# A change to a kernel

A Trainium2 kernel in raw Bass. Each change is traced through the code before it is run; then its result is given, and at the end why.

## The inputs

The reference program's inputs, by name, type and shape:

~~~text
x: float32 [6250, 48]
src: int32 [206250]
dst: int32 [206250]
edge_attr_40: float32 [206250, 40]
edge_weight: float32 [206250]
node_type_119: int32 [6250]
node_vec: float32 [6250]
L1_gnn_W1: float32 [48, 40]
L1_gnn_b1: float32 [48]
L1_gnn_W2: float32 [48, 48]
L1_gnn_b2: float32 [48]
L1_gnn_emb: float32 [119, 32]
L1_gnn_adaptW: float32 [32, 32]
L1_gnn_gamma: float32 [48]
L1_gnn_beta: float32 [48]
~~~

## The kernel

This version passes the check below. Parts that the changes do not touch are left out, as marked.

~~~python
from collections import namedtuple
from contextlib import ExitStack, contextmanager
import concourse.bass as bass
from concourse import mybir
F32 = mybir.dt.float32
F16 = mybir.dt.float16
BF16 = mybir.dt.bfloat16
I32 = mybir.dt.int32
ALU = mybir.AluOpType
ACT = mybir.ActivationFunctionType
AX = mybir.AxisListType
P = 128
# ... lines 13 to 33 left out
S = 7
R = CLASSES * S
# ... lines 36 to 39 left out
CAP = 256
CLEAR = 192
CLEAR_EDGE = 128
EARLY = 96
ECOLS = EARLY * R // P
COLS = (CAP - EARLY) * R // P
ROW_SHARE = float(-(-65536 // S))
EARLY_FROM = NT - NB - 4
SPARE = NB * CAP
PERM = SPARE + NT * P
EX = EM + 3 * C // 2
TW = C + EM + 1
WX = C + EM
WW = WX + 3
AT = (0, WW, WW + WX)
PHASES = tuple((a, min(a + 3, HS)) for a in range(0, HS, 3))
NPH = len(PHASES)
MAGIC = 0x5F3759DF
ROUND = 12582912.0
OR = 3
DEEP = 2048
Programs = namedtuple("Programs", "sync gpsimd tensor scalar vector")
def bc_mid(ap, n):
    return ap.unsqueeze(1).broadcast_to([ap.shape[0], n, ap.shape[1]])
def bc_last(ap, n):
    return ap.unsqueeze(2).broadcast_to([ap.shape[0], ap.shape[1], n])
def wait_apart(e, sem, value, passed):
    e.wait_ge(sem, value)
    e.sem_inc(passed, 1)
def over_tiles(e, n, slots, *steps):
    steps = [(step, lag, begin[0] if begin else 0) for step, lag, *begin in steps]
    first = slots + n % slots + (slots if max(lag for _, lag, _ in steps) > n % slots else 0)
    assert all(lag <= first - slots for _, lag, _ in steps)
    late = [lag + begin for _, lag, begin in steps if begin]
    def unrolled(times):
        for t in times:
            for step, lag, begin in steps:
                if begin <= t - lag < n:
                    step(*divmod(t - lag, slots))
    def looped(a, b, with_late):
        with e.Fori(a, b) as turn:
            for k in range(slots):
                for step, lag, begin in steps:
                    if with_late or not begin:
                        ahead, s = divmod(n % slots + k - lag, slots)
                        step(turn + ahead if ahead else turn, s)
    a, b = first // slots, n // slots
    unrolled(range(first))
    if late:
        until, again = (min(late) - n % slots) // slots, -(-(max(late) - n % slots) // slots)
        looped(a, until, False)
        unrolled(range(until * slots + n % slots, again * slots + n % slots))
        looped(again, b, True)
    else:
        looped(a, b, False)
    unrolled(range(n, n + max(lag for _, lag, _ in steps)))
def since(i, s, n):
    return not isinstance(i, int) or U * i + s >= n
def is_last(i, s):
    return isinstance(i, int) and U * i + s == NT - 1
def build(nc, x, src, dst, edge_attr, edge_weight, node_type, node_vec, W1T, b1, W2T, b2,
          emb, embT, adaptWT, gamma, beta, out):
    table0 = nc.dram_tensor("table0", (NODE_ROWS + P, EX), F32).ap()
    type_rows = nc.dram_tensor("type_rows", (NEL, 2 * EM), F32).ap()
    dst_row = nc.dram_tensor("dst_row", (K, P), BF16).ap()
    dst_pid = nc.dram_tensor("dst_pid", (P, K), I32).ap()
    src_pid = nc.dram_tensor("src_pid", (P, K), I32).ap()
    weights = nc.dram_tensor("weights", (P, K), F32).ap()
    queries = nc.dram_tensor("queries", (P, NP2 * EM), F32).ap()
    far_rows = nc.dram_tensor("far_rows", (NODE_ROWS, TW), F32).ap()
    slots = nc.dram_tensor("slots", (PERM * R, RC), BF16).ap()
    perm = slots.rearrange("(r j) c -> r (j c)", j=R)
    ctx = ExitStack()
    with ctx:
        def sb(name, shape, dt=F32, to=ctx):
            return to.enter_context(nc.sbuf_tensor(name, shape, dt))
        def ps(name, shape, dt=F32, to=ctx):
            return to.enter_context(nc.psum_tensor(name, shape, dt))
        def sem(name, to=ctx):
            return to.enter_context(nc.semaphore(name))
# ... lines 120 to 126 stand in the diff
        before16 = sb("before16", [P, P], BF16)
        lowered = sb("lowered", [P, P], BF16)
        ones16 = sb("ones16", [P, P], BF16)
        number = sb("number", [P, P, G], BF16)
        key16 = sb("key16", [P, K], BF16)
        bkt16 = sb("bkt16", [P, K], BF16)
        w16 = sb("w16", [P, K], BF16)
        base = sb("base", [P, NP2, C])
        dinv = sb("dinv", [P, NP2])
        nv = sb("nv", [P, NP2])
        fixed = sb("fixed", [P, NP2, 3, EM + 1], BF16)
        rstart_t = sb("rstart_t", [NB + 1, NT])
        delta_t = sb("delta_t", [NB + 1, NT])
        rstart16 = sb("rstart16", [P, NB], BF16)
        near = sb("near", [P, 1], I32)
        gidx = sb("gidx", [P, U, G], I32)
        w1 = sb("w1", [2 * RA, 2 * C])
        w2 = sb("w2", [2 * C + 1, 2 * C])
        b1c = sb("b1c", [2 * C, 1])
        gam = sb("gam", [P, C])
        bet = sb("bet", [P, C])
        agg = sb("agg", [P, NP2, MW])
        PART = -(-NP2 // 4)
        PARTS = [(a, min(a + PART, NP2)) for a in range(0, NP2, PART)]
        def in_waves(*stages):
            for wave in range(len(PARTS) + len(stages) - 1):
                for j, stage in enumerate(stages):
                    if stage and 0 <= wave - j < len(PARTS):
                        stage(wave - j, *PARTS[wave - j])
        WB = -(-K // P)
        with ExitStack() as ph:
            pid_i = sb("pid_i", [P, K], I32, ph)
            lo16 = sb("lo16", [P, K], BF16, ph)
            hi16 = sb("hi16", [P, K], BF16, ph)
            src_i = sb("src_i", [P, K], I32, ph)
            src_f = sb("src_f", [P, K], F32, ph)
            twice = sb("twice", [P, K], F32, ph)
            low_i = sb("low_i", [P, K], I32, ph)
            dst_i = sb("dst_i", [P, K], I32, ph)
            dst_f = sb("dst_f", [P, K], F32, ph)
            chunk = sb("chunk", [P, K], F32, ph)
            place = sb("place", [P, K], F32, ph)
            b_f = sb("b_f", [P, K], F32, ph)
            xin = sb("xin", [P, NP2, C], F32, ph)
            z_i = sb("z_i", [P, NP2], I32, ph)
            embt = sb("embt", [EM, NEL], F32, ph)
            adt = sb("adt", [EM, EM], F32, ph)
            trow = sb("trow", [NEL, 2 * EM], F32, ph)
            tile_no = sb("tile_no", [P, NT], F32, ph)
            oh_lo = sb("oh_lo", [P, OR, P, G], BF16, ph)
            oh_hi = sb("oh_hi", [P, OR, HB, G], BF16, ph)
            by_col = sb("by_col", [P, OR, G, HB], BF16, ph)
            band = sb("band", [P, 2 * NT], BF16, ph)
            zeros = sb("zeros", [P, (CAP - CLEAR) * ROW // P], BF16, ph)
            zero16 = sb("zero16", [P, 512], BF16, ph)
            tab = sb("tab", [P, NP2, EM + EX], F32, ph)
            xs = sb("xs", [P, NP2, C], F32, ph)
            deg1 = sb("deg1", [P, NP2], F32, ph)
            half = sb("half", [P, NP2], F32, ph)
            near_1 = sb("near_1", [P, NP2], F32, ph)
            rows_i = sb("rows_i", [P, NB], I32, ph)
            rows_f = sb("rows_f", [P, NB], F32, ph)
            rows16 = sb("rows16", [P, NB], BF16, ph)
            goes_on = sb("goes_on", [P, NB], F32, ph)
            run_r = sb("run_r", [P, NB], F32, ph)
            edges_f = sb("edges_f", [P, NB], F32, ph)
            first_b = sb("first_b", [P, NB], F32, ph)
            spare_g = sb("spare_g", [P, 1], F32, ph)
            at_row = sb("at_row", [P, NB + 1], F32, ph)
            rstart = sb("rstart", [P, NB + 1], F32, ph)
            delta = sb("delta", [P, NB + 1], F32, ph)
            bad = sb("bad", [P, 1], F32, ph)
            bad16 = sb("bad16", [P, 1], BF16, ph)
            over16 = sb("over16", [P, 1], BF16, ph)
            since_due = sb("since_due", [P, NB], F32, ph)
            short = sb("short", [P, NB], F32, ph)
            shorts = sb("shorts", [P, 1], F32, ph)
            ok = sb("ok", [P, 4], F32, ph)
            qps = ps("qps", [NEL, EM], F32, ph)
            deg = ps("deg", [P, 512], F32, ph)
# ... lines 207 to 224 left out
            with nc.Block() as block:
# ... lines 226 to 266 left out
                    e.wait_ge(types_in, 64)
                    e.wait_ge(tready, 1)
                    e.dma_start(type_rows, trow[:, :]).then_inc(tstored, 16)
                    e.wait_ge(chunked, 1)
                    e.activation(chunk[:, :], dst_f[:, :], ACT.Copy, scale=1.0 / H, bias=(SHIFT + 0.5 - H / 2) / H
                                 ).then_inc(a_own, 1)
                    e.wait_ge(a_own, 1)
                    e.activation(chunk[:, :], chunk[:, :], ACT.Copy, bias=ROUND).then_inc(a_own, 1)
                    e.wait_ge(a_own, 2)
                    e.activation(chunk[:, :], chunk[:, :], ACT.Copy, bias=-ROUND).then_inc(a_own, 1)
                    e.wait_ge(a_own, 3)
                    e.activation(place[:, :], chunk[:, :], ACT.Copy, scale=2.0, bias=float(SHIFT)).then_inc(chunked, 1)
                    def lay(i, s):
                        t = U * i + s
                        e.wait_ge(oh_ready, 2 * (t + 1))
                        if since(i, s, OR):
                            e.wait_ge(oh_used, t - OR + 2)
                        e.activation(by_col[:, s % OR], oh_hi[:, s % OR].rearrange("p b g -> p g b"), ACT.Copy
                                     ).then_inc(laid, 1)
                    over_tiles(e, NT, U, (lay, 0))
                    def high_part(k, a, b):
                        e.wait_ge(xready, k + 1)
                        if k == 0:
                            e.wait_ge(types_got, 16 * NP2)
                        e.activation(parts[:, a:b, 0:C], xs[:, a:b, :], ACT.Copy).then_inc(highs, 1)
                    def middle_part(k, a, b):
                        e.wait_ge(rested, k + 1)
                        e.activation(parts[:, a:b, C:2 * C], xs[:, a:b, :], ACT.Copy).then_inc(mids, 1)
                    in_waves(high_part, middle_part)
                    for k, to in enumerate((rstart_t, delta_t)):
                        e.wait_ge(rows_turned, k + 1)
                        e.activation(to[:, :], turned_f[:, k, 0:NT], ACT.Copy)
                @block.tensor
                def _(e):
                    e.wait_ge(types_in, 64)
                    e.matmul(qps[:, :], embt[:, :], adt[:, :], start=True, stop=True).then_inc(qready, 1)
                    e.wait_ge(keyed, 4)
                    e.matmul(deg[:, :], zero16[:, 0:P], zero16[:, :], start=True, stop=False,
                             skip_group_check=True)
                    e.matmul(tot_bank[:, :], zero16[:, 0:P], zero16[:, :], start=True, stop=False,
                             skip_group_check=True).then_inc(oh_used, 1)
                    def count(i, s):
                        t = U * i + s
                        e.wait_ge(laid, t + 1)
                        for g in range(G):
                            e.matmul(deg[:, 0:NP2], oh_lo[:, s % OR, :, g], by_col[:, s % OR, g, 0:NP2],
                                     start=False, stop=False, skip_group_check=True)
                        by_class = by_col[:, s % OR].rearrange("p (k q) b -> p k q b", q=CC)
                        for q in range(CC):
                            mm = e.matmul(tot[0:NT], band[:, bass.ds(NT - 1 - t, NT)], by_class[:, :, q, :],
                                          start=False, stop=False, skip_group_check=True)
                        mm.then_inc(oh_used, 1)
                    over_tiles(e, NT, U, (count, 0))
                    e.matmul(deg[:, :], zero16[:, 0:P], zero16[:, :], start=False, stop=True,
                             skip_group_check=True)
                    e.matmul(tot_bank[:, :], zero16[:, 0:P], zero16[:, :], start=False, stop=True,
                             skip_group_check=True).then_inc(counted, 1)
                    e.wait_ge(rows_ok, 1)
                    e.matmul(cum[0:NT], before16[0:NT, 0:NT], rows16[0:NT, :], start=True, stop=True)
                    e.matmul(all_rows, ones16[0:NT, :], rows16[0:NT, :], start=True, stop=True).then_inc(cum_ok, 1)
                    e.wait_ge(rows_set, 1)
                    for k, of in enumerate((rstart, delta)):
                        e.transpose(turned_f[:, k, 0:NT], of[0:NT, :], ident[0:NT, 0:NT]).then_inc(rows_turned, 1)
                    e.wait_ge(bad_ok, 2)
                    e.matmul(faults[:, :], ones16[:, :], bad16[:, :], start=True, stop=False)
                    e.matmul(faults[:, :], ones16[0:NT, :], over16[0:NT, :], start=False, stop=True
                             ).then_inc(fault_ok, 1)
                @block.gpsimd
                def _(e):
                    own = [0]
                    def done(ins):
                        ins.then_inc(g_own, 1)
                        own[0] += 1
                        e.wait_ge(g_own, own[0])
                    e.iota(iota_f[:, :], [[1, P]], base=0, channel_multiplier=0,
                           allow_small_or_imprecise_dtypes=True).then_inc(io, 1)
                    e.iota(iota_p[:, :], [[0, 1]], base=0, channel_multiplier=1,
                           allow_small_or_imprecise_dtypes=True).then_inc(io, 1)
                    e.memset(zeros[:, :], 0.0).then_inc(blank, 1)
                    e.iota(tile_no[:, :], [[1, NT]], base=0, channel_multiplier=0,
# ... lines 347 to 353 stand in the diff
                    e.iota(spare_g[:, :], [[0, 1]], base=SPARE, channel_multiplier=P,
                           allow_small_or_imprecise_dtypes=True).then_inc(io, 1)
                    e.iota(since_due[:, 0:1], [[0, 1]], base=-(EARLY_FROM + NB - 3), channel_multiplier=1,
                           allow_small_or_imprecise_dtypes=True).then_inc(io, 1)
                    e.iota(since_due[:, 1:NB], [[-1, NB - 1]], base=-(EARLY_FROM - 2), channel_multiplier=1,
                           allow_small_or_imprecise_dtypes=True).then_inc(io, 1)
                    e.wait_ge(io, 8)
                    e.wait_ge(chunked, 2)
                    done(e.tensor_tensor(place[:, :], place[:, :], dst_f[:, :], ALU.add))
                    e.tensor_copy(dst_i[:, :], place[:, :]).then_inc(dst_done, 1)
                    by_tile = "p (t g) -> p t g"
                    done(e.tensor_tensor(b_f[:, :].rearrange(by_tile, g=G), chunk[:, :].rearrange(by_tile, g=G),
                                         bc_last(tile_no[:, :], G), ALU.subtract))
                    e.nop().then_inc(dst_done, 1)
                    e.wait_ge(types_in, 64)
                    e.wait_ge(tstored, 16)
                    for h in range(NP2):
                        e.indirect_dma_start(out=tab[:, h, 0:2 * EM], out_offset=None, in_=type_rows,
                                             in_offset=bass.IndirectOffsetOnAxis(ap=z_i[:, h:h + 1], axis=0)
                                             ).then_inc(types_got, 16)
                    e.wait_ge(types_got, 16 * NP2)
                @block.vector
                def _(e):
                    steps = [0]
                    def done(ins):
                        ins.then_inc(v, 1)
                        steps[0] += 1
                        e.wait_ge(v, steps[0])
                    e.memset(w1[:, :], 0.0).then_inc(wz, 1)
                    e.memset(w2[:, :], 0.0).then_inc(wz, 1)
                    e.memset(zero16[:, :], 0.0).then_inc(keyed, 1)
                    e.memset(ones16[:, :], 1.0).then_inc(keyed, 1)
                    done(e.memset(band[:, :], 0.0))
                    e.memset(band[:, NT - 1:NT], 1.0).then_inc(keyed, 1)
                    e.wait_ge(io, 1)
                    e.tensor_copy(number[:, :, :], bc_last(iota_f[:, :], G)).then_inc(keyed, 1)
                    e.wait_ge(src_in, 16)
                    e.tensor_copy(src_f[:, :], src_i[:, :])
                    done(e.tensor_scalar(twice[:, :], src_i[:, :], SHIFT + 0.5 - H / 2, 1.0 / H, ALU.add, ALU.mult))
                    done(e.tensor_scalar(twice[:, :], twice[:, :], ROUND, None, ALU.add))
                    done(e.tensor_scalar(twice[:, :], twice[:, :], -ROUND, 2.0, ALU.add, ALU.mult))
                    done(e.scalar_tensor_tensor(pid_i[:, :], twice[:, :], float(SHIFT), src_f[:, :], ALU.add, ALU.add))
                    e.tensor_scalar(src_i[:, :], pid_i[:, :], 7, None, ALU.logical_shift_right).then_inc(mapped, 1)
                    e.tensor_scalar(low_i[:, :], pid_i[:, :], P - 1, None, ALU.bitwise_and).then_inc(mapped, 1)
                    e.tensor_copy(gidx[:, :, :], pid_i[:, 0:U * G].rearrange("p (s g) -> p s g", g=G))
                    e.wait_ge(mapped, 2)
                    e.tensor_copy(hi16[:, :], src_i[:, :]).then_inc(mapped, 1)
                    e.tensor_copy(lo16[:, :], low_i[:, :]).then_inc(mapped, 1)
                    e.wait_ge(mapped, 4)
                    e.wait_ge(keyed, 4)
                    def onehots(i, s):
                        t = U * i + s
                        if since(i, s, OR):
                            e.wait_ge(oh_used, t - OR + 2)
                        e.tensor_tensor(oh_hi[:, s % OR], number[:, 0:HB, :],
                                        bc_mid(hi16[:, bass.ds(t * G, G)], HB),
                                        ALU.is_equal).then_inc(oh_ready, 1)
                        e.tensor_tensor(oh_lo[:, s % OR], number[:, :, :], bc_mid(lo16[:, bass.ds(t * G, G)], P),
                                        ALU.is_equal).then_inc(oh_ready, 1)
                    over_tiles(e, NT, U, (onehots, 0))
                    e.memset(goes_on[:, :], 1.0).then_inc(keyed, 1)
                    e.wait_ge(keyed, 5)
                    e.wait_ge(io, 2)
                    done(e.tensor_scalar(ident[:, :], iota_f[:, :], iota_p[:, 0:1], None, ALU.is_equal))
                    e.tensor_copy(ident16[:, :], ident[:, :])
                    e.tensor_scalar(ident_r[:, :], ident[:, :], float(S), None, ALU.mult)
                    done(e.tensor_scalar(before16[:, :], iota_f[:, :], iota_p[:, 0:1], None, ALU.is_gt))
                    e.scalar_tensor_tensor(lowered[:, :], ident[:, :], -float(DEEP), before16[:, :], ALU.mult,
                                           ALU.add)
                    e.wait_ge(dst_done, 2)
                    done(e.scalar_tensor_tensor(b_f[:, :], b_f[:, :], -1.0, b_f[:, :], ALU.add, ALU.mult))
                    done(e.tensor_reduce(bad[:, :], b_f[:, :], AX.X, ALU.add))
                    done(e.tensor_scalar(bad16[:, :], bad[:, :], 0.0, None, ALU.is_gt))
                    e.nop().then_inc(bad_ok, 1)
                    e.wait_ge(counted, 1)
                    done(e.tensor_scalar(deg1[:, :], deg[:, 0:NP2], 1.0, None, ALU.add))
                    e.tensor_scalar(half[:, :], deg1[:, :], -0.5, None, ALU.mult)
                    done(e.tensor_scalar(near_1[:, :].bitcast(I32), deg1[:, :].bitcast(I32), 1, None,
                                         ALU.logical_shift_right))
                    done(e.tensor_scalar(dinv[:, :].bitcast(I32), near_1[:, :].bitcast(I32), -1.0, float(MAGIC),
# ... lines 434 to 453 left out
                    def rows_16(k, a, b):
                        if k == 0:
                            done(e.tensor_scalar(n_rows, edges_f[0:NT, :], float(S - 1), ROW_SHARE, ALU.add, ALU.mult))
# ... lines 457 to 498 left out
        x1 = base
        scattered = [sem(f"scattered{s}") for s in range(2)]
        weights_out = sem("weights_out")
        def tile_programs(ph):
# ... lines 503 to 510 left out
            oh_r = sb("oh_r", [P, G, S, P], BF16, ph)
            spot = sb("spot", [P, 2, G], F32, ph)
# ... lines 513 to 547 left out
            (sx, ohd, ohb, oht, ohr, summed, taken, halved, chain, normed, win_h, win_r, win_m, win_l, win_ok,
             hidden, hid_sb, ranked, placed, routing, rows_ok, picked, got_ok, gated, own, gate_used,
             val_ok, high, rested, mid, split_ok, stepped, group_rows, ones_ok) = (
                sem(n) for n in ("sx", "ohd", "ohb", "oht", "ohr", "summed_f", "taken", "halved", "chain",
                                     "normed", "win_h", "win_r", "win_m", "win_l", "win_ok", "hidden", "hid_sb",
                                     "ranked", "placed", "routing", "rows_ok_f", "picked",
# ... lines 554 to 562 left out
            room = oh_r[:, :, :, :].rearrange("p c j q -> p (c j q)").bitcast(F32)
# ... lines 564 to 627 left out
            def gpsimd(e, go_on):
                def gather(i, s):
# ... lines 630 to 633 left out
                    if since(i, s, U):
                        wait_apart(e, index_in[s], 16 * i, passed)
# ... lines 636 to 639 left out
                def scatter(i, s):
                    t = U * i + s
                    e.wait_ge(sx, t + 1)
                    wait_apart(e, rows_ok, 2 * NPH * (t + 1), passed)
# ... lines 644 to 649 left out
            def tensor(e, go_on):
# ... lines 651 to 714 left out
                def routes(m):
                    def step(i, s):
# ... lines 717 to 719 left out
                        for phase, (a, b) in enumerate(PHASES):
                            n = NPH * (2 * t + m) + phase
                            if since(i, s, 1) or m or phase >= 2:
                                e.wait_ge(rows_ok, n - 1)
                            for j in range(a, b):
                                k, slot_of = divmod(HS * m + j, S)
                                for c in range(CC * k, CC * (k + 1)):
                                    mm = e.matmul(route[:, (NPH * m + phase) % 2, RC * (j - a):RC * (j - a + 1)],
                                                  oh_r[:, c, slot_of, :], parts[:, s % 2, c, :],
                                                  start=(c == CC * k), stop=(c == CC * k + CC - 1))
                            mm.then_inc(routing, 1)
# ... lines 731 to 775 left out
            def scalar(e, go_on):
# ... lines 777 to 785 left out
                def put_routed(m, first, last):
                    def step(i, s):
# ... lines 788 to 790 left out
                        for phase in range(first, last):
                            a, b = PHASES[phase]
                            e.wait_ge(routing, NPH * (2 * t + m) + phase + 1)
                            e.activation(routed[:, s % 2, RC * (HS * m + a):RC * (HS * m + b)],
                                         route[:, (NPH * m + phase) % 2, 0:RC * (b - a)], ACT.Copy
# ... lines 796 to 804 left out
                def window_high(i, s):
# ... lines 806 to 810 left out
                    if since(i, s, U):
                        wait_apart(e, picked, 4 * (k - 2), passed)
# ... lines 813 to 836 left out
                def put_got(m):
                    def step(i, s):
# ... lines 839 to 845 left out
                        if since(i, s, 2):
                            e.wait_ge(routing, 2 * NPH * (U * i + s - 1))
# ... lines 848 to 885 left out
                e.dma_start(q_s, queries.rearrange("p (h c) -> p h c", c=EM)).then_inc(all_at, 16)
                e.wait_ge(w_turned, 1)
                for half in range(-(-WB // 8)):
                    n = min(8, WB - 8 * half)
                    full = n if K >= P * (8 * half + n) else n - 1
                    if full:
                        e.activation(w_t[:, 8 * half:8 * half + full, :].rearrange("p b q -> p (b q)"),
                                     turned[:, half, 0:P * full], ACT.Copy).then_inc(a_own, 1)
                    if full < n:
                        e.activation(w_t[0:K % P, 8 * half + full, :],
                                     turned[0:K % P, half, P * full:P * n], ACT.Copy).then_inc(a_own, 1)
                e.wait_ge(a_own, W_PUT)
                if K >= P:
                    e.dma_start(dst_row[0:K // P * P, :].rearrange("(b q) c -> q b c", q=P),
                                w_t[:, 0:K // P, :]).then_inc(w_out, 16)
                if K % P:
                    e.dma_start(dst_row[K // P * P:K, :], w_t[0:K % P, K // P, :]).then_inc(w_out, 16)
                count = [W_PUT]
                def own(ins):
                    ins.then_inc(a_own, 1)
                    count[0] += 1
                    e.wait_ge(a_own, count[0])
                e.wait_ge(all_at, 64)
                own(e.activation(turn, dist, ACT.Copy, scale=1.0 / (2 * CUTOFF)))
                own(e.activation(turn, turn, ACT.Copy, bias=ROUND))
                own(e.activation(turn, turn, ACT.Copy, bias=-ROUND))
                e.wait_ge(rest_ok, 1)
                own(e.activation(turn, turn, ACT.Sin, scale=3.1415925))
                own(e.activation(turn, turn, ACT.Square))
                own(e.activation(turn, turn, ACT.Copy, scale=-1.0, bias=1.0))
                own(e.activation(fixed[:, :, 0, 0:EM], q_s, ACT.Copy))
                e.wait_ge(query_r, 1)
                own(e.activation(fixed[:, :, 1, 0:EM], q_s, ACT.Copy))
                e.wait_ge(weighed, 1)
                e.dma_start(weights, turn).then_inc(weights_out, 16)
                e.wait_ge(w_out, 16 * ((K >= P) + (K % P > 0)))
                e.wait_ge(weights_out, 16)
                with when(e, 1):
                    over_tiles(e, NT, U, (take_sums, 1), (silu(0), 4), (put_got(0), 4), (put_got(1), 4), (silu(1), 4),
                               (put_routed(0, 0, NPH), 5), (put_early, 6, EARLY_FROM), (window_high, 1), (put_high(0), 4),
                               (put_routed(1, 0, 3), 5), (early_places, 5, EARLY_FROM), (window_middle, 1), (put_middle(0), 4),
                               (put_high(1), 4), (put_routed(1, 3, NPH), 5), (window_halves, 1),
                               (put_middle(1), 4))
                    go_on(e)
            def vector(e, go_on):
                def onehots(i, s):
                    t = U * i + s
                    if since(i, s, 2):
                        e.wait_ge(summed, t - 1)
                    e.tensor_tensor(oh_d[:, s % 2], number[:, :, :], bc_mid(w16[:, bass.ds(t * G, G)], P),
                                    ALU.is_equal).then_inc(ohd, 1)
                def buckets(i, s):
                    t = U * i + s
                    e.tensor_tensor(oh_b[:, :, :], number[:, 0:NB, :], bc_mid(bkt16[:, bass.ds(t * G, G)], NB),
                                    ALU.is_equal).then_inc(ohb, 1)
                def places(i, s):
                    e.wait_ge(row_in[s % 2], 16 * (pair_of(i, s) + 1))
                    e.tensor_scalar(oh_t[:, s % 2], oh_t[:, s % 2], iota_p[:, 0:1], None, ALU.is_equal
                                    ).then_inc(oht, 1)
                def spots(i, s):
                    e.wait_ge(ranked, U * i + s + 1)
                    e.tensor_reduce(spot[:, s % 2, :], ranks_of.rearrange("p b q -> p q b"),
                                    AX.X, ALU.min).then_inc(placed, 1)
                def steps_of_groups(i, s):
                    t = U * i + s
                    if since(i, s, 1):
                        e.wait_ge(group_rows, t)
                    e.tensor_tensor(step_at[:, :], iota_f[0:NB + 1, :],
                                    rstart_t[:, bass.ds(t, 1)].broadcast_to([NB + 1, P]), ALU.is_ge
                                    ).then_inc(stepped, 1)
                def put_rows(i, s):
                    t = U * i + s
                    if since(i, s, U):
                        e.wait_ge(scattered[s % 2], 16 * (pair_of(i, s) - U // 2 + 1))
                    e.wait_ge(group_rows, t + 1)
                    e.tensor_scalar(sidx[:, s:s + 1], row_of, iota_p[:, 0:1], None,
                                    ALU.add).then_inc(sx, 1)
                def route_onehots(m):
                    def step(i, s):
                        t = U * i + s
# ... lines 966 to 974 stand in the diff
                def normalize(i, s):
                    last = is_last(i, s)
                    if s % 2 == 0 and not last:
                        return
                    k = pair_of(i, s)
                    even, odd, before = s // 2 * 2, s // 2 * 2 + 1, (s // 2 * 2 - 1) % U
                    count = [0]
                    def done(ins):
                        ins.then_inc(chain, 1)
                        count[0] += 1
                        e.wait_ge(chain, PS * k + count[0])
                    lower, upper = slice(0, P // 2), slice(P // 2, P)
                    e.wait_ge(taken, U * i + s + 1)
                    if since(i, s, 2):
                        e.tensor_tensor(both[lower, :], ssum[lower, even], ssum[lower, before], ALU.add
                                        ).then_inc(halved, 1)
                    else:
                        e.tensor_copy(both[lower, :], ssum[lower, even]).then_inc(halved, 1)
                    if s % 2:
                        e.tensor_tensor(both[upper, :], ssum[upper, even], ssum[upper, odd], ALU.add
                                        ).then_inc(halved, 1)
                    else:
                        e.tensor_copy(both[upper, :], ssum[upper, even]).then_inc(halved, 1)
                    e.wait_ge(halved, 2 * (k + 1))
                    done(e.tensor_reduce(y[:, :], both[:, :].rearrange("p (k c) -> p c k", c=C), AX.X, ALU.add))
                    done(e.scalar_tensor_tensor(y[:, :], y[:, :], dinv[:, bass.ds(k, 1)],
                                                base[:, bass.ds(k, 1), :].rearrange("p o c -> p (o c)"),
                                                ALU.mult, ALU.add))
                    done(e.bn_stats(stat[:, :], y[:, :]))
                    e.sem_inc(passed, 1)
                    done(e.bn_aggr(mv[:, :], stat[:, :]))
                    ve, nh, root, c = (small[:, j:j + 1] for j in range(4))
                    done(e.tensor_scalar(ve, mv[:, 1:2], EPS, None, ALU.add))
                    done(e.tensor_scalar(nh, ve, -0.5, None, ALU.mult))
                    done(e.tensor_scalar(c.bitcast(I32), ve.bitcast(I32), 1, None, ALU.logical_shift_right))
                    done(e.tensor_scalar(root.bitcast(I32), c.bitcast(I32), -1.0, float(MAGIC), ALU.mult, ALU.add))
                    for _ in range(3):
                        done(e.scalar_tensor_tensor(c, root, nh, root, ALU.mult, ALU.mult))
                        done(e.scalar_tensor_tensor(root, c, 1.5, root, ALU.add, ALU.mult))
                    xs = x1[:, bass.ds(k, 1), :].rearrange("p o c -> p (o c)")
                    done(e.tensor_scalar(xs, y[:, :], mv[:, 0:1], root, ALU.subtract, ALU.mult))
                    if since(i, s, 2):
                        e.wait_ge(win_m, k)
                        e.wait_ge(win_l, k)
                    e.tensor_scalar(hm[:, :], xs, nv[:, bass.ds(k, 1)], None, ALU.mult).then_inc(normed, 1)
                    e.nop().then_inc(chain, PS - count[0])
                def less_first(i, s):
                    if s % 2 == 0 and not is_last(i, s):
                        return
                    k = pair_of(i, s)
                    even = s // 2 * 2
                    e.wait_ge(win_h, 4 * (k + 1))
                    e.tensor_tensor(hm[:, :], hm[:, :], win[:, even, 0:C], ALU.subtract).then_inc(win_r, 1)
                def less_second(i, s):
                    if s % 2 == 0 and not is_last(i, s):
                        return
                    k = pair_of(i, s)
                    even = s // 2 * 2
                    e.wait_ge(win_m, k + 1)
                    e.tensor_tensor(win[:, even, AT[2]:AT[2] + C], hm[:, :], win[:, even, AT[1]:AT[1] + C], ALU.subtract
                                    ).then_inc(win_l, 1)
                def keys(i, s):
                    t = U * i + s
                    if since(i, s, 2):
                        wait_apart(e, routing, 2 * NPH * (t - 1), passed)
                    if not since(i, s, 1):
                        e.wait_ge(weights_out, 16)
                    e.tensor_copy(parts[:, s % 2, :, RC - 1], key16[:, bass.ds(t * G, G)]).then_inc(split_ok, 1)
                def early_onehots(i, s):
                    if not visits(i, s):
                        return
                    v = visit(i, s)
                    wait_apart(e, ecopied, 2 * v + 1, passed)
                    if not isinstance(v, int) or v > 0:
                        e.wait_ge(esummed, v)
                    for a in range(0, ECOLS, G):
                        b = min(a + G, ECOLS)
                        oh = e.tensor_tensor(eoh[:, :, a:b], number[:, :, 0:b - a], bc_mid(emine[:, a:b], P),
                                             ALU.is_equal)
                    oh.then_inc(emade, 1)
# ... lines 1055 to 1062 left out
                def product(m):
                    def step(i, s):
# ... lines 1065 to 1078 left out
                        if m == 0:
                            wait_apart(e, weight_in[s], 16 * (i + 1), passed)
# ... lines 1081 to 1110 left out
                done(e.tensor_tensor(base[:, :, :], x_s, bc_last(d2, C), ALU.mult))
# ... lines 1112 to 1138 left out
        def far_programs(ph):
# ... lines 1140 to 1190 left out
            def gpsimd(e, go_on):
# ... lines 1192 to 1195 left out
                with when(e, 0):
                    e.wait_ge(weights_out, 16)
                    e.iota(iota_n[:, :], [[1, NODE_ROWS]], base=0, channel_multiplier=0,
                           allow_small_or_imprecise_dtypes=True).then_inc(io, 1)
                    with e.Fori(0, K) as j:
                        wait_apart(e, asked, j + 1, passed)
# ... lines 1202 to 1205 left out
                    with e.Fori(0, K) as j:
                        wait_apart(e, asked1, 2 * j + 2, passed)
# ... lines 1208 to 1261 left out
            def vector(e, go_on):
# ... lines 1263 to 1267 left out
                with when(e, 0):
# ... lines 1269 to 1277 left out
                    with e.Fori(0, K) as j:
                        wait_apart(e, used, j + 1, passed)
# ... lines 1280 to 1289 left out
                    done(e.tensor_tensor(y[:, :, :], y[:, :, :], base[:, :, :], ALU.add))
# ... lines 1291 to 1302 left out
                    with e.Fori(0, NT) as t:
                        for c in range(G):
# ... lines 1305 to 1307 left out
                            def own(ins):
                                ins.then_inc(col1, 1)
                                count[0] += 1
                                wait_apart(e, col1, 9 * j + count[0], passed)
                            wait_apart(e, used1, j + 1, passed)
# ... lines 1313 to 1315 left out
                            wait_apart(e, picked1, 32 * j + 32, passed)
                            own(e.tensor_tensor(prod[:, :], at_s[:, 0:EM], at_d[:, C:C + EM], ALU.mult))
                            own(e.tensor_reduce(logit[:, :], prod[:, :], AX.X, ALU.add))
                            wait_apart(e, gated, 2 * t + c // (G // 2) + 1, passed)
# ... lines 1320 to 1603 left out
~~~

## The check

Each version is built for the chip and then run in the instruction-level simulator with its race detector on. The run must end, and the outputs must be finite and agree with the reference within bounds. A version can fail by a data race, a semaphore race, a deadlock, NaN or inf, wrong values, a read of memory that it has not written, or a refusal by the build. The simulator fills memory that was never written with NaN and refuses most reads of bytes that still belong to an earlier tile. The race detector takes semaphore waits and drains, with what follows from them, as order. Queue order serves between TensorE's matmuls and transposes, except in the row-tile case below; on another engine it does not order a compute instruction's write after an earlier compute instruction's read, whatever the distance. It also counts as data races, when nothing orders them, two engines on one PSUM bank and 32-partition quadrant, reads included; two matmuls from different row tiles of one tiling mode into one bank and quadrant; and two Pool instructions in which different Q7 cores both read or both write the same 16 partitions, the cores being counted from each operand's start partition. A wait on an engine's compute instruction covers its earlier compute instructions. Most reads of SBUF or PSUM bytes last written under another tensor's name are refused, padding included.

## Change 1, to the kernel above

~~~diff
--- before.py
+++ after.py
@@ -120,7 +120,7 @@
         passed = sem("passed")
         iota_f = sb("iota_f", [P, P])
         iota_p = sb("iota_p", [P, 1])
-        iota_r = sb("iota_r", [P, S, P], F16)
+        iota_r = sb("iota_r", [P, S, P + 2], F16)
         ident = sb("ident", [P, P])
         ident16 = sb("ident16", [P, P], BF16)
         ident_r = sb("ident_r", [P, P], BF16)
@@ -347,7 +347,7 @@
                            allow_small_or_imprecise_dtypes=True).then_inc(io, 1)
                     e.wait_ge(dst_in, 16)
                     e.tensor_copy(dst_f[:, :], dst_i[:, :]).then_inc(chunked, 1)
-                    e.iota(iota_r[:, :, :], [[1, S], [S, P]], base=-DEEP, channel_multiplier=0,
+                    e.iota(iota_r[:, :, 0:P], [[1, S], [S, P]], base=-DEEP, channel_multiplier=0,
                            allow_small_or_imprecise_dtypes=True).then_inc(io, 1)
                     e.iota(first_b[:, :], [[CAP, NB]], base=0, channel_multiplier=0,
                            allow_small_or_imprecise_dtypes=True).then_inc(io, 1)
@@ -966,9 +966,9 @@
                         if m == 0:
                             wait_apart(e, placed, t + 1, passed)
                         if since(i, s, 1):
-                            wait_apart(e, routing, NPH * (2 * (t - 1) + m + 1), passed)
+                            pass
                         for c in range(HC * m, HC * (m + 1)):
-                            oh = e.tensor_scalar(oh_r[:, c], iota_r[:, :, :], spot[:, s % 2, c:c + 1], None,
+                            oh = e.tensor_scalar(oh_r[:, c], iota_r[:, :, 0:P], spot[:, s % 2, c:c + 1], None,
                                                  ALU.is_equal)
                         oh.then_inc(ohr, 1)
                     return step
~~~

### Trace

1. The hunks, in order.
   - Hunk 1: `iota_r` goes from `[P, S, P]` to `[P, S, P + 2]` F16. The SBUF row grows from 7·128·2 = 1792 B to 7·130·2 = 1820 B.
   - Hunk 2: the Pool iota writes `iota_r[:, :, 0:P]`.
   - Hunk 3: in `route_onehots`, the `wait_apart(e, routing, NPH * (2 * (t - 1) + m + 1), passed)` becomes `pass`. The `tensor_scalar` that writes `oh_r[:, c]` now reads `iota_r[:, :, 0:P]`.

2. Space and shape. Growth is 28 B per partition, so no sum is needed. The iota pattern `[[1, S], [S, P]]` yields 7 × 128 values, and the slice is 7 × 128. The value at (j, q) stays j + 7q − 2048. Row pitch is 260 B, a multiple of 2, so every F16 start is element-aligned. Closed.

3. Are the two pad columns ever read? The printed reader takes `0:P`, the columns the iota wrote, under the same name. Columns 128 and 129 stay unwritten and unread there. The iota still gives one `io` increment, so `e.wait_ge(io, 8)` counts as before. Closed for the printed lines.

4. Operand legality of the new read. Output `oh_r[:, c]` is `[P, 7, 128]` BF16, the input is `[P, 7, 128]` with steps 130 and 1, and the scalar `spot[:, s % 2, c:c + 1]` is `[P, 1]` F32. All are in SBUF and all start at partition 0. The Trainium skill lets the Vector engine's two-port mode take an outermost dimension that is odd and equal on both sides. The result does not depend on the mode. Closed.

5. The lost wait, by number. The value of `HS` is not printed, so NPH stays symbolic. `oh_r` is `sb("oh_r", [P, G, S, P], BF16, ph)`: it has no tile index and so one copy for all tiles. TensorE reads it in `routes(m)` as `oh_r[:, c, slot_of, :]` and ends each phase with `mm.then_inc(routing, 1)`.
   - t = 0: `since(i, s, 1)` was false, so no wait was there and none is missed.
   - t = 1, m = 0: the old wait was routing ≥ NPH, meaning the first half of tile 0 had been read. For m = 1 it was routing ≥ 2·NPH.
   - A middle t = 10, m = 0: the old value was 19·NPH.
   - The last t = NT − 1, m = 1: the old value was NPH·(2·NT − 2), the end of tile NT − 2.

   Question: does another wait order these overwrites after those reads?

6. `wait_apart(e, placed, t + 1, passed)` stands for m = 0 only. `placed` is incremented by the Vector engine's own `spots`, after `e.wait_ge(ranked, U * i + s + 1)`. `ranked` comes from TensorE's ranking of tile t. It would cover `routes` of t − 1 only if TensorE issues those routes before that ranking. The TensorE step list is left out, so no order is claimed. Nothing in the ranking's data needs `oh_r`.

7. `keys` has `wait_apart(e, routing, 2 * NPH * (t - 1), passed)`. For tile t that covers routing through tile t − 2, one tile short. At t = 2 it is 2·NPH, the end of tile 0, while `oh_r` for tile 2 needs tile 1. It would serve only if `keys` of tile t + 1 preceded `route_onehots` of t. The Vector step list is left out too, so this path stays unshown.

8. Other Vector waits. `put_rows` waits on `group_rows` and `scattered`, `onehots` on `summed`, and `normalize` on `taken`, `win_m` and `win_l`. None names `routing` at tile t − 1. `scattered` for `since(i, s, U)` looks back U tiles or so. On ScalarE, `put_got` waits 2·NPH·(t − 1), again tile t − 2. The forward edge `ohr` orders read after write only. So the suspicion follows through: the Vector write of `oh_r[:, 0]` for tile 1 can meet TensorE's read for tile 0.

9. Does dropping the `sem_inc(passed, 1)` strand anything? No printed line waits on `passed`; it is only incremented. No cycle arises from a removed wait. `routing` keeps its increments and its other waiters. Closed for deadlock in the printed code.

10. Weighing. The padding is sound. The removed wait was the only printed guard of a single-buffered operand against the next tile's write, across two engines. The detector would report the unordered pair before any wrong value reaches the comparison. The remaining chance of a pass lies in the unseen step orders giving the same order by `ranked` or by an earlier `keys`. The forecast is a data race on `oh_r`.

Verdict before the run: it fails with a data race (chance of passing: 23 in 100).

### Result

The version failed with a data race.

~~~text
RaceCondition: Single-core race (core 0)
WRITE(oh_r) without proper synchronization with prior op READ(oh_r) which is PE instruction #2258, but this WRITE is only synchronized with PE instructions through #2232.
Prior Instruction I-5625 :  PE Matmult wait:S[ohr]>=1 out=[dt.float32@route_set:[[1024, 128], [1, 148]]] in=[dt.bfloat16@parts_set:[[4736, 128], [1, 148]], dt.bfloat16@oh_r_set:[[14336, 128], [1, 128]]] start_tensor_calc=True stop_tensor_calc=False tile_size=(128, 128) tile_position=(0, 0) 
Current Instruction I-20918 : DVE TensorScalarPtr out=[dt.bfloat16@oh_r_set:[[14336, 128], [1, 896]]] in=[dt.float16@iota_r_set:[[910, 128], [130, 7], [1, 128]], dt.float32@spot_set+16:[[32, 128], [1, 1]]] op0=AluOpType.is_equal reverse0=False op1=AluOpType.bypass reverse1=False apply_transpose=False is_tensor_scalar_addr=False is_scalar_tensor_tensor=False is_tensor_tensor_scan=False negate_second_output=False 
~~~

## Trying a fix

Steps 5 and 8 found this fault: the DVE write of `oh_r[:, 0]` (I-20918) lacks order after PE #2258 (I-5625, `ohr` >= 1), being synchronized with PE only through #2232. The repair must restore the `routing` wait for the preceding tile's half; `pass` set this off.

~~~diff
--- before.py
+++ after.py
@@ -967,5 +967,5 @@
                             wait_apart(e, placed, t + 1, passed)
                         if since(i, s, 1):
-                            pass
+                            wait_apart(e, routing, NPH * (2 * (t - 1) + m + 1), passed)
                         for c in range(HC * m, HC * (m + 1)):
                             oh = e.tensor_scalar(oh_r[:, c], iota_r[:, :, 0:P], spot[:, s % 2, c:c + 1], None,
~~~

The wait holds each half's overwrite until TensorE has counted the same half of tile t - 1, so the reads precede the write. It is the wait of the passing kernel and adds no new cycle. The padded `iota_r` stays, read only in its 128 written columns; 28 more bytes per partition and any left-out reader of `iota_r` are the remaining risks, both small. Chance of passing: 96 in 100.

The patched version passed the check.

The run confirms that the restored `routing` wait removes the reported race, and that the wait and the padded `iota_r` pass together. It does not show any other line that needed the wait; the patched version was not run on a chip. The patch cures the fault. It gives up the removal of the wait. The one-hot writes of a half again follow the preceding tile's routing reads through that half; for the first half they may still overlap the preceding tile's reads of the second. That each half of `routes` reads only the columns its own half of `route_onehots` writes rests on `HS`, `HC` and `CC`, whose lines are left out. The padding stays.

## Why change 1 failed

The deciding rule is that a write on one engine must be ordered after an earlier read of the same bytes on another, by a wait that covers the read or by what follows from other waits. It comes from the check's text and the message. Before the change, the wait on `routing` in `route_onehots` gave that order, half by half, for the single copy of `oh_r`.

On a chip the engines run in parallel and synchronise only through semaphores, as the Trainium skill's architecture page says; routing could then multiply by the next tile's one-hots. Not run on a chip.

The trace in hindsight. Step 5 found the missing order, and steps 6 to 8 looked for a substitute. The failing run settles the doubt left in steps 6 and 7, which rested on left-out step lists: neither path gave the order. The patched version passed with the wait back and the padding kept, which bears out steps 2 to 4 for the padding.

The deciding steps 5 and 8 hold. Step 5's values recount: 19·NPH at t = 10, m = 0, and NPH·(2·NT − 2) for the last half. Step 1's 1820 B agrees with the message's pitch of 910 F16 elements. Step 8's pair, tile 0 against tile 1, is likely the one named.

To carry over. When a wait before a write to a single-copy buffer is removed, check whether a remaining wait of the writer, directly or through the waits of another engine, covers the last read of the bytes about to be overwritten, and count how far back each of them reaches.
